# A change to a kernel

A Trainium2 kernel in raw Bass. Each change is traced through the code before it is run; then its result is given, and at the end why.

## The inputs

From the reference program:

~~~python
kernel_name = 'mk_adaln_attn_ffn_d1_seqx_r4_608ff7'
~~~

The reference program's inputs, by name, type and shape:

~~~text
x: float32 [64, 64, 512]
itok_B_0_7: int32 [64]
itok_B_0_6: int32 [64]
L0_cond_weights: float32 [8, 64, 64]
L0_attn_Wq: float32 [512, 2048]
L0_attn_Wk: float32 [512, 2048]
L0_attn_Wv: float32 [512, 2048]
L0_attn_Wb: float32 [512, 16]
L0_attn_bb: float32 [16]
L0_attn_Wg: float32 [512, 2048]
L0_attn_Wo: float32 [2048, 512]
L0_attn_qconv_w: float32 [2048, 4]
L0_attn_qconv_b: float32 [2048]
L0_attn_kconv_w: float32 [2048, 4]
L0_attn_kconv_b: float32 [2048]
L0_attn_qn_w: float32 [128]
L0_attn_qn_b: float32 [128]
L0_attn_kn_w: float32 [128]
L0_attn_kn_b: float32 [128]
L0_cond2_W: float32 [512, 512]
L0_cond2_A: float32 [8, 16, 512]
L0_cond2_Bm: float32 [8, 512, 16]
L0_cond2_scalings: float32 [8]
L0_ffn_weight: float32 [512, 512]
L0_ffn_bias: float32 [512]
~~~

## The kernel

This version passes the check below. Parts that the changes do not touch are left out, as marked.

~~~python
from contextlib import ExitStack
import concourse.bass as bass
from concourse import mybir
F32 = mybir.dt.float32
F32R = mybir.dt.float32r
BF16 = mybir.dt.bfloat16
I32 = mybir.dt.int32
ALU = mybir.AluOpType
ACT = mybir.ActivationFunctionType
AX = mybir.AxisListType
P = 128
LN_EPS = 1e-5
# ... lines 13 to 15 left out
SLOT_TILES = {
# ... lines 17 to 34 left out
    15: ([("v", 0, 3, 1), ("v", 0, 3, 2)],
         [("v", 0, 3, 3), ("cond", 1, None, 0), ("cond", 1, None, 1), ("cond", 1, None, 2), ("cond", 1, None, 3)]),
}
FIRST_TILES = {
    0: ([], [("ad", 0, None, 0)]),
# ... lines 40 to 46 stand in the diff
END_TILES = {
    0: ([("o", -1, 2, 0), ("o", -1, 2, 1)], [("o", -1, 2, 2), ("o", -1, 2, 3)]),
    4: ([("o", -1, 3, 0), ("o", -1, 3, 1), ("x2", -1, None, 0), ("o", -1, 3, 2), ("x2", -1, None, 1), ("o", -1, 3, 3)],
# ... lines 50 to 54 left out
}
NO_BANK = ("small", "quant", "ad", "gam")
SPLIT_PARTS = {0: [("v", 0), ("v", 1)], 1: [("v", 2), ("v", 3)], 4: [("v", 4), ("v", 5)], 5: [("v", 6), ("v", 7)],
# ... lines 58 to 64 stand in the diff
                   kconv_w, kconv_b, qn_w, qn_b, kn_w, kn_b, W2, A2, B2, scalings, ffn_w, ffn_b, out):
    B, L, D = x.shape
    H = Wb.shape[1]
    DK = Wq.shape[1] // H
    KC = D // P
    TOK = B * L
    GROUP = 512
    GROUPS = TOK // GROUP
    HT = GROUP // P
    ROWS = GROUP // L
    SET = 4
    SETS = H // SET
    UNITS = GROUPS * H
    HALF = GROUP // 2
    HROWS = ROWS // 2
    NAD, RANK = A2.shape[0], A2.shape[1]
# ... lines 81 to 86 stand in the diff
    w_heads = {n: w.rearrange("(k p) (h c) -> h p k c", p=P, c=P) for n, w in (("q", Wq), ("k", Wk), ("g", Wg))}
    wv_parts = Wv.rearrange("(k p) (s c) -> s k p c", p=P, s=SETS)
    wo_rows = Wo.rearrange("(h p) d -> h p d", p=P)
    keep_rows = nc.dram_tensor("keep_rows", [H, TOK], F32).ap()
    parts = {n: nc.dram_tensor(f"parts_{n}", [H, P, 2, 512], F32).ap() for n in "qkgvo"}
    parts_w2 = nc.dram_tensor("parts_w2", [KC, P, 2, 512], F32).ap()
    m_rows = nc.dram_tensor("m_rows", [4, GROUP], F32).ap()
    r_rows = nc.dram_tensor("r_rows", [4, GROUP], F32).ap()
    gamma_row = nc.dram_tensor("gamma_row", [D], F32).ap()
    with ExitStack() as ctx:
        def sb(name, shape, dt=F32):
            return ctx.enter_context(nc.sbuf_tensor(name, shape, dt))
# ... lines 99 to 108 left out
        y = {n: sb(f"y_{n}", [P, Y_RING, GROUP]) for n in "qk"}
        sq = {n: sb(f"sq_{n}", [P, 2, GROUP]) for n in "qk"}
        rstd = sb("rstd", [P, GROUP])
        keep = sb("keep", [P, 2, HALF])
        decay = sb("decay", [P, HALF])
        gt = sb("gt", [P, GT_RING, GROUP])
        rows_b = sb("rows_b", [P, 2, D])
        gamma_b, bias_b = rows_b[:, 0, :], rows_b[:, 1, :]
# ... lines 117 to 123 stand in the diff
        b_hi, b_lo = sb("b_hi", [P, D], F32R), sb("b_lo", [P, D], F32R)
        xam = sb("xam", [P, HALF])
        xam_hi, xam_lo = sb("xam_hi", [P, HALF], F32R), sb("xam_lo", [P, HALF], F32R)
        x2_hi, x2_lo = sb("x2_hi", [P, KC, HALF], F32R), sb("x2_lo", [P, KC, HALF], F32R)
        wb = sb("wb", [P, 2 * KC * H + P - H], F32R)
        ident = sb("ident", [P, P])
        ident_bf = sb("ident_bf", [P, P], BF16)
        ident_in = sb("ident_in", [P, HT, L])
        mean = sb("mean", [P, 32])
        conv = sb("conv", [P, 2, H, 5])
        ln = {"q": sb("ln_q", [P, 3]), "k": sb("ln_k", [P, 3])}
        bb_col = sb("bb_col", [H, 1])
        ad_scale = sb("ad_scale", [P, B])
        subj_row = sb("subj_row", [1, B], I32)
        cond_pair = sb("cond_pair", [P, HT, P])
        beta_tok = sb("beta_tok", [P, HT, H])
        eps_ln = sb("eps_ln", [P, 1])
        st = sb("st", [P, 12, HT])
        pj_a, pj_b = bank("pj_a"), bank("pj_b")
        stat = bank("stat")
        m0 = bank("m0")
        ring = [bank(f"ring{i}") for i in range(TILE_RING)]
# ... lines 146 to 157 stand in the diff
            var scores r_out r_in_q0 r_in_k0 r_in_q1 r_in_k1 weighed
            tap0_q tap0_k tap_q tap_k silu_q silu_k c_q c_k gated
            sq_q sq_k seed newton_a newton_b rr n_q n_k aff_q aff_k
            scanned og_odd oghi oglo ht_hi beta_done keep_done x2_hi xam_mul xam_hi xam_lo ssq absmax small
            row_seed qa qb quant biased scaled""".split()
        S = {n: sem(n) for n in names}
        def tiles_at(U, at):
# ... lines 165 to 173 left out
        for U in range(SLOTS):
# ... lines 175 to 178 left out
        def ring_bank(kind, n, t):
            return ring[ring_no[kind, n, t] % TILE_RING]
        def made(kind, n, t=0):
            no = ring_no[kind, n, t]
            return S[f"ring_mm{no % TILE_RING}"], no // TILE_RING + 1
        def taken(kind, n, t=0):
            no = ring_no[kind, n, t]
            return S[f"ring_free{no % TILE_RING}"], no // TILE_RING + 1
        def made_sem(kind, n, t=0):
            return made(kind, n, t)[0]
        def taken_sem(kind, n, t=0):
            return taken(kind, n, t)[0]
        def split_blocks(U):
# ... lines 192 to 198 stand in the diff
            if name in "qkg":
                return w_both[name][:, 0], w_both[name][:, 1]
            return w_big[name][:, 0, n % 4, :], w_big[name][:, 1, n % 4, :]
        def block_both(name, n):
            if name in "qkg":
                return w_both[name][:].rearrange("p t k c -> p t (k c)").bitcast(F32)
            return w_big[name][:, :, n % 4, :].bitcast(F32)
        def block_src(name, n):
            if name in "qkg":
                return w_heads[name][n]
            return wv_parts[n // 4, n % 4] if name == "v" else wo_rows[n]
        def raw_slot(name, no):
            t = raw[no % RAW_SLOTS]
            return t.rearrange("p (k c) -> p k c", k=KC) if name in "qkg" else t
# ... lines 213 to 221 left out
        def _(sp):
            def save(name, n):
                sp.dma_start(parts[name][n], block_both(name, n)).then_inc(S[f"saved_{name}"], 16)
            saved = [0]
            def save_splits(end):
                while saved[0] < end:
# ... lines 228 to 240 stand in the diff
                elif g > 1:
# ... lines 242 to 249 stand in the diff
                    sp.dma_start(cond_pair[at:at + L, b // 2, at:at + L], cond_w[subj]).then_inc(S["cond_in"], 16)
            def load_head(name, u):
# ... lines 252 to 254 left out
                sp.dma_start(block_both(name, u % H), parts[name][u % H]).then_inc(S[f"w{name}_in"], 16)
            def load_keep(u):
                g, h = divmod(u, H)
                if h == 0:
                    sp.wait_ge(S["keep_out"], 16 * (g + 1))
                if u > 1:
                    sp.wait_ge(S["scanned"], u - 1)
                rows = keep_rows[h:h + 1, g * GROUP:(g + 1) * GROUP].rearrange("o (i b t) -> o b i t", b=2, t=L)
                for b in range(2):
                    sp.dma_start(keep[b * L:(b + 1) * L, u % 2, :].rearrange("p (i t) -> p i t", t=L),
                                 rows[:, b].broadcast_to([L, HT, L])).then_inc(S[f"keep_in{u % 2}"], 16)
            def send_means(m):
                sp.wait_ge(S["mean_kept"], m + 1)
                for j in range(4 if m else 0):
                    sp.wait_ge(S[f"m_in_{'qk'[j % 2]}{j // 2}"], 16 * m)
                sp.dma_start(m_rows, rstd[0:P:32, :]).then_inc(S["m_out"], 16)
                sp.wait_ge(S["m_out"], 16 * (m + 1))
                for j in range(4):
                    x_ = "qk"[j % 2]
                    if m:
                        sp.wait_ge(S[f"n_{x_}"], 2 * m - 1 + j // 2)
                    sp.dma_start(sq[x_][:, j // 2, :], m_rows[j:j + 1, :].broadcast_to([P, GROUP])
                                 ).then_inc(S[f"m_in_{x_}{j // 2}"], 16)
            def send_rstd(m):
                sp.wait_ge(S["rr"], m + 1)
                for j in range(4 if m else 0):
                    sp.wait_ge(S[f"r_in_{'qk'[j % 2]}{j // 2}"], 16 * m)
                sp.dma_start(r_rows, rstd[0:P:32, :]).then_inc(S["r_out"], 16)
                sp.wait_ge(S["r_out"], 16 * (m + 1))
                for j in range(4):
                    x_ = "qk"[j % 2]
                    sp.dma_start(sq[x_][:, j // 2, :], r_rows[j:j + 1, :].broadcast_to([P, GROUP])
                                 ).then_inc(S[f"r_in_{x_}{j // 2}"], 16)
# ... lines 288 to 294 left out
            def load_o(s, part):
                if part == 0:
                    if s % SETS:
                        sp.wait_ge(*made("o", s - 1, HT - 1))
                    else:
                        sp.wait_ge(*made("h", s // SETS - 1, HT - 1))
                n = (s % SETS) * SET + part
                sp.dma_start(block_both("o", n), parts["o"][n]).then_inc(S["wo_in"], 16)
            def load_last_w2(part):
                if part == 0:
                    sp.wait_ge(*made("v", GROUPS * SETS - 1, HT - 1))
                sp.dma_start(block_both("v", part), parts_w2[part]).then_inc(S["wv_in"], 16)
            def load_w2(g, part):
                if part == 0:
                    sp.wait_ge(*made("o", SETS * g + SETS - 1, HT - 1))
                    if g == 0:
                        sp.wait_ge(S["saved_o"], 16 * H)
                        sp.wait_ge(S["w2_out"], 64)
# ... lines 313 to 332 stand in the diff
            def load_late():
                sp.dma_start(ad_src[:, 0:B].bitcast(I32), adapters.rearrange("(o b) -> o b", o=1).broadcast_to([P, B])
                             ).then_inc(S["late_in"], 16)
# ... lines 336 to 347 stand in the diff
                if h == (1 if g == GROUPS else 2) and g > 1:
                    for part in range(SET):
# ... lines 350 to 353 left out
                if U == UNITS:
                    for part in range(SET):
                        load_last_w2(part)
# ... lines 357 to 389 stand in the diff
                    sp.wait_ge(S["keep_done"], 2 * g + 2)
                    sp.dma_start(keep_rows[:, g * GROUP:(g + 1) * GROUP], keep_row_).then_inc(S["keep_out"], 16)
                if U == H + 4:
                    sp.wait_ge(S["w_split"], len(split_order))
                    sp.wait_ge(S["gamma_out"], 16)
                    sp.dma_start(gamma_b, gamma_row.rearrange("(o d) -> o d", o=1).broadcast_to([P, D])).then_inc(S["rows_in"], 16)
                    sp.dma_start(bias_b, ffn_b.rearrange("(o d) -> o d", o=1).broadcast_to([P, D])).then_inc(S["rows_in"], 16)
# ... lines 397 to 414 left out
        def _(pool):
# ... lines 416 to 432 left out
            def split_lo(block_):
                name, n = block_
                no = split_no[block_]
                hi, lo = block_tile(name, n)
                pool.wait_ge(S["w_hi_done"], no + 1)
                G.tensor_tensor(lo, raw_slot(name, no), hi.bitcast(F32), ALU.subtract).then_inc(S["w_split"], 1)
# ... lines 439 to 446 left out
            def affine(u):
                for x_ in "qk":
                    pool.wait_ge(S[f"n_{x_}"], u + 1)
                    c = y[x_][:, u % Y_RING, :]
                    G.tensor_scalar(c, c, ln[x_][:, 2:3], ln[x_][:, 1:2], ALU.mult, ALU.add).then_inc(S[f"aff_{x_}"], 1)
            def add_bias(g, t):
                if g == 0 and t == 0:
                    pool.wait_ge(S["rows_in"], 32)
                pool.wait_ge(*made("x2", g, t))
                a = acc[:, g % 2, t, :]
                G.tensor_tensor(a, a, bias_b, ALU.add).then_inc(S["biased"], 1)
            for b in split_blocks(-1):
                split_lo(b)
            for U in range(SLOTS):
                g, h = divmod(U, H)
                blocks = split_blocks(U) if U < H + 3 else []
                if 0 <= U - 5 < UNITS:
# ... lines 464 to 478 stand in the diff
                        add_bias(g - 1, t)
                elif h in (7, 9) and 1 <= g < GROUPS:
# ... lines 481 to 483 left out
        def _(dve):
            V = nc.vector
            count = [0]
            def step(ins):
                count[0] += 1
                ins.then_inc(S["setup_dve"], 1)
                dve.wait_ge(S["setup_dve"], count[0])
            dve.wait_ge(S["setup_pool"], 8)
            step(V.tensor_scalar(mean[:], ident[:, 0:32], 0.0, 1.0 / P, ALU.mult, ALU.add))
            step(V.tensor_copy(ident_bf[:], ident[:]))
            for t in range(HT):
# ... lines 495 to 505 stand in the diff
            late = [0]
            def late_step(ins):
                late[0] += 1
                ins.then_inc(S["late_dve"], 1)
                dve.wait_ge(S["late_dve"], late[0])
            def adapter_scales():
                dve.wait_ge(S["late_in"], 16 * LATE_LOADS)
                hot = st[:, 2:4, :].rearrange("p a b -> p (a b)")
                late_step(V.tensor_reduce(st[:, 4, 0:1], hot, AX.X, ALU.add))
                late_step(V.tensor_copy(ad_scale[:], ad_src[:, 0:B].bitcast(I32)))
                late_step(V.tensor_scalar(ad_scale[:], ad_scale[:], st[:, 4, 0:1], ad_src[:, 64:65], ALU.is_equal, ALU.mult))
            def split_setup(kind, t):
                dve.wait_ge(*made(kind, 0, t))
                bank_ = ring_bank(kind, 0, t)
                if kind == "sw":
# ... lines 521 to 530 stand in the diff
                assert late[0] == LATE_GAMMA
                late_step(V.tensor_scalar(st[:, 5, :], st[:, 1, :], FFN_EPS, None, ALU.add))
                late_step(V.reciprocal(st[:, 6, :], st[:, 5, :]))
                for t in range(KC):
                    f = ffn_src[:, t, :]
                    late_step(V.tensor_scalar(f, f, st[:, 6, t:t + 1], ROUND, ALU.mult, ALU.add))
                for t in range(KC):
                    f = ffn_src[:, t, :]
                    late_step(V.tensor_scalar(f, f, ROUND, 1.0, ALU.subtract, ALU.min))
                dve.wait_ge(*made("bt", 0))
                dve.wait_ge(S["keep_out"], 16)
# ... lines 542 to 544 left out
            def keep_ternary(t):
                dve.wait_ge(*made("st", 0, t))
                V.tensor_copy(tern[:, :, t * P:(t + 1) * P], ring_bank("st", 0, t)[:].bitcast(BF16)[:, 0:D]
                              .rearrange("p (k c) -> p k c", k=KC)).then_inc(taken_sem("st", 0, t), 1)
# ... lines 549 to 552 left out
                                ht_hi[:, :, t * P:(t + 1) * P].bitcast(F32), ALU.subtract).then_inc(taken_sem("cond", g, t), 1)
# ... lines 554 to 581 left out
            def x2_low(g, t):
                dve.wait_ge(S["x2_hi"], g * HT + t + 1)
                cols = slice(t % 2 * P, t % 2 * P + P)
# ... lines 585 to 623 left out
            def quantize(g, t):
                no = HT * g + t + 1
# ... lines 626 to 635 left out
            def scale_out(g, t):
                bank_ = ring_bank("f", g, t)
                dve.wait_ge(*made("f", g, t))
                if g == 0 and t == 0:
                    dve.wait_ge(S["rows_in"], 32)
# ... lines 641 to 645 left out
                V.tensor_tensor(a, a, bank_[:], ALU.add).then_inc(taken_sem("f", g, t), 1)
            def take(U, at):
                for kind, n, t in tiles_at(U, at):
                    if kind == "cond":
                        cond_lo(n, t)
                    elif kind == "ad":
                        adapter_scales()
                    elif kind in ("sa", "sb", "sw"):
# ... lines 654 to 659 stand in the diff
                        keep_row(n)
                    elif kind == "bt":
# ... lines 662 to 695 left out
            def newton(m):
# ... lines 697 to 702 left out
                V.scalar_tensor_tensor(out=rstd[:], in0=stat[:], scalar=3.0, in1=rstd[:], op0=ALU.subtract, op1=ALU.mult
                                       ).then_inc(S["rr"], 1)
            def normalise(u):
                for x_ in "qk":
                    dve.wait_ge(S[f"r_in_{x_}{u % 2}"], 16 * (u // 2 + 1))
                    c = y[x_][:, u % Y_RING, :]
                    V.tensor_tensor(c, c, sq[x_][:, u % 2, :], ALU.mult).then_inc(S[f"n_{x_}"], 1)
            def weigh(u):
                dve.wait_ge(S["scores"], u + 1)
                dve.wait_ge(S["scanned"], u + 1)
                V.tensor_tensor(decay[:], m0[:, 0:HALF], decay[:], ALU.mult).then_inc(S["weighed"], 1)
            def gate_out(u):
                dve.wait_ge(*made("pv", u))
                dve.wait_ge(S["gated"], u + 1)
                t = gt[:, u % GT_RING, :]
                for b, bank_ in enumerate((ring_bank("pv", u, 0), m0)):
                    th = even_odd(t, b)
                    V.tensor_tensor(th, bank_[:, 0:HALF].rearrange("p (i t) -> p i t", t=L), th, ALU.mult
# ... lines 721 to 726 stand in the diff
                if U % 2 == 0 and 4 <= U <= UNITS + 2:
                    normalise(U - 4)
                    normalise(U - 3)
                if U < UNITS:
                    taps("q", U)
                    taps("k", U)
                if U % 2 and 3 <= U <= UNITS + 1:
# ... lines 734 to 744 left out
        def _(act):
# ... lines 746 to 752 left out
            def split_hi(block_):
                name, n = block_
                no = split_no[block_]
                act.wait_ge(S[f"raw_in{no % RAW_SLOTS}"], 16 * (no // RAW_SLOTS + 1))
                if name in "qkg":
                    if n:
                        act.wait_ge(S[f"proj_{name}"], n)
                        act.wait_ge(S[f"saved_{name}"], 16 * n)
                else:
                    if n >= SET:
                        act.wait_ge(*made(name, n // SET - 1, HT - 1))
                        act.wait_ge(S[f"saved_{name}"], 16 * (n // SET * SET))
                    elif name == "o":
                        act.wait_ge(S["w2_out"], 64)
                A.activation(block_tile(name, n)[0], raw_slot(name, no), ACT.Identity).then_inc(S["w_hi_done"], 1)
# ... lines 768 to 789 left out
            def dense_out(g, t):
                bank_ = ring_bank("h", g, t)
# ... lines 792 to 804 left out
            def turned(g, t):
# ... lines 806 to 812 left out
            def take(U, at):
                for kind, n, t in tiles_at(U, at):
# ... lines 815 to 826 left out
                    elif kind == "xqt":
                        turned(n, t)
            def squares(x_, u):
                act.wait_ge(S[f"c_{x_}"], u + 1)
                A.activation(sq[x_][:, u % 2, :], y[x_][:, u % Y_RING, :], ACT.Square).then_inc(S[f"sq_{x_}"], 1)
            def keep_means(m):
                act.wait_ge(S["mean_made"], m + 1)
# ... lines 834 to 839 stand in the diff
                if u >= Y_RING:
                    act.wait_ge(S["scores"], u - Y_RING + 1)
                A.activation(y[x_][:, u % Y_RING, :], pj[x_][:], ACT.Identity, scale=conv[:, i, h, 3:4], bias=conv[:, i, h, 4:5]
                             ).then_inc(S[f"tap0_{x_}"], 1)
# ... lines 844 to 847 left out
            def seed(m):
                act.wait_ge(S["var"], m + 1)
                act.wait_ge(S["m_out"], 16 * (m + 1))
                A.activation(rstd[:], stat[:], ACT.Abs_reciprocal_sqrt, bias=eps_ln[:]).then_inc(S["seed"], 1)
            def gate(u):
# ... lines 853 to 855 left out
                A.activation(gt[:, u % GT_RING, :], pj["g"][:], ACT.Silu).then_inc(S["gated"], 1)
            def gated_hi(u):
                act.wait_ge(*taken("pv", u))
                act.wait_ge(S["og_odd"], u + 1)
# ... lines 860 to 871 stand in the diff
                    gated_hi(U - 5)
                if U < UNITS:
# ... lines 874 to 900 stand in the diff
                        squares("q", u)
                        squares("k", u)
                take(U, 1)
        @block.tensor
        def _(pe):
            T = nc.tensor
# ... lines 907 to 913 left out
            pe.wait_ge(S["setup_pool"], 2)
            def free_bank(kind, n, t=0):
                no = ring_no[kind, n, t]
                if no >= TILE_RING:
                    pe.wait_ge(S[f"ring_free{no % TILE_RING}"], no // TILE_RING)
# ... lines 919 to 925 stand in the diff
                                  cond_pair[:, t, :], start=True, stop=True)
# ... lines 927 to 932 stand in the diff
                      ).then_inc(made_sem("z", g), 1)
            def make_beta_columns(g):
                pe.wait_ge(*taken("z", g))
                free_bank("bt", g)
                for i in range(HT):
                    mm = T.transpose(ring_bank("bt", g, 0)[:, i * H:(i + 1) * H], beta_row[:, i * P:(i + 1) * P],
                                     ident[0:H, 0:H])
                mm.then_inc(made_sem("bt", g), 1)
            def make_v(s, t):
                if t == 0:
                    if s < SETS:
                        pe.wait_ge(S["w_split"], split_no["v", s * SET + 3] + 1)
# ... lines 945 to 947 left out
                cols = slice(t * P, (t + 1) * P)
                three(ring_bank("v", s, t)[:], [(ht_hi[:, k, cols], ht_lo[:, k, cols], w_big["v"][:, 0, k, :], w_big["v"][:, 1, k, :])
                                                for k in range(KC)]).then_inc(made_sem("v", s, t), 1)
            def make_o(s, t):
# ... lines 952 to 958 left out
                cols = slice(t * P, (t + 1) * P)
# ... lines 960 to 962 left out
            def turn_x2(g, t):
                pe.wait_ge(*taken("o", SETS * g + SETS - 1, t))
                free_bank("x2", g, t)
                for k in range(KC):
                    mm = T.transpose(ring_bank("x2", g, t)[:, k * P:(k + 1) * P], acc[:, g % 2, t, k * P:(k + 1) * P], ident[:])
# ... lines 968 to 973 left out
            def dense(g, t):
# ... lines 975 to 982 left out
                cols = slice(t % 2 * P, t % 2 * P + P)
# ... lines 984 to 987 left out
            def turn_xq(g, t):
                pe.wait_ge(S["quant"], HT * g + t + 1)
                free_bank("xqt", g, t)
                for k in range(KC):
                    mm = T.transpose(ring_bank("xqt", g, t)[:].bitcast(BF16)[:, k * P:(k + 1) * P],
                                     xq[:, t % 2, k * P:(k + 1) * P], ident_bf[:])
                mm.then_inc(made_sem("xqt", g, t), 1)
            def ffn(g, t):
                pe.wait_ge(*taken("xqt", g, t))
                free_bank("f", g, t)
                for k in range(KC):
                    mm = T.matmul(ring_bank("f", g, t)[:], xqt[:, t % 2, k * P:(k + 1) * P], tern[:, k, :],
                                  start=(k == 0), stop=(k == KC - 1))
                mm.then_inc(made_sem("f", g, t), 1)
            def turn_setup(kind, t):
                if kind == "sw":
                    pe.wait_ge(S["dense_in"], 16)
                elif kind == "st":
                    pe.wait_ge(S["late_dve"], LATE_TERN)
                else:
                    pe.wait_ge(S["late_in"], 16 * LATE_LOADS)
                free_bank(kind, 0, t)
                bank_ = ring_bank(kind, 0, t)
                for k in range(KC):
                    cols = slice(k * P, (k + 1) * P)
                    if kind == "st":
# ... lines 1014 to 1028 stand in the diff
                        make_beta_columns(n)
                    elif kind == "v":
                        make_v(n, t)
# ... lines 1032 to 1059 left out
            def means(m):
# ... lines 1061 to 1064 left out
                for j in range(4):
                    mm = T.matmul(stat[32 * j:32 * j + 32, :], mean[:], y["qk"[j % 2]][:, (2 * m + j // 2) % Y_RING, :],
                                  start=True, stop=True)
                mm.then_inc(S["mean_made"], 1)
            def variance(m):
# ... lines 1070 to 1072 left out
                for j in range(4):
                    mm = T.matmul(stat[32 * j:32 * j + 32, :], mean[:], sq["qk"[j % 2]][:, j // 2, :], start=True, stop=True)
                mm.then_inc(S["var"], 1)
            def score(u):
# ... lines 1077 to 1081 left out
                for b in range(ROWS):
                    cols, at = slice(b * L, (b + 1) * L), L * (b % 2)
                    mm = T.matmul(m0[at:at + L, b // 2 * L:(b // 2 + 1) * L], ck[:, cols], cq[:, cols], start=True, stop=True)
                mm.then_inc(S["scores"], 1)
            def attend(u):
                s, j = divmod(u, SET)
                pe.wait_ge(S["weighed"], u + 1)
                pe.wait_ge(*taken("v", s, HT - 1))
                free_bank("pv", u)
                for b in range(ROWS):
                    at, cols = L * (b % 2), slice(b // 2 * L, (b // 2 + 1) * L)
# ... lines 1093 to 1098 stand in the diff
            for U in range(SLOTS):
                if U < UNITS:
                    project("q", U)
                if U % 2 == 0 and 2 <= U <= UNITS:
                    means(U // 2 - 1)
                if U < UNITS:
# ... lines 1105 to 1131 left out
    for i, (shape, dtype) in enumerate(_OUTS):
# ... lines 1133 to 1137 left out
~~~

## The check

Each version is built for the chip and then run in the instruction-level simulator with its race detector on. The run must end, and the outputs must be finite and agree with the reference within bounds. A version can fail by a data race, a semaphore race, a deadlock, NaN or inf, wrong values, a read of memory that it has not written, or a refusal by the build. The simulator fills memory that was never written with NaN and refuses most reads of bytes that still belong to an earlier tile. The race detector takes semaphore waits and drains, with what follows from them, as order. Queue order serves between TensorE's matmuls and transposes, except in the row-tile case below; on another engine it does not order a compute instruction's write after an earlier compute instruction's read, whatever the distance. It also counts as data races, when nothing orders them, two engines on one PSUM bank and 32-partition quadrant, reads included; two matmuls from different row tiles of one tiling mode into one bank and quadrant; and two Pool instructions in which different Q7 cores both read or both write the same 16 partitions, the cores being counted from each operand's start partition. A wait on an engine's compute instruction covers its earlier compute instructions. Most reads of SBUF or PSUM bytes last written under another tensor's name are refused, padding included.

## Change 1, to the kernel above

~~~diff
--- before.py
+++ after.py
@@ -40,7 +40,7 @@
     1: ([("sa", 0, None, 0)], [("sb", 0, None, 0)]),
     2: ([], [("sw", 0, None, 0)]),
     3: ([], [("sw", 0, None, 1), ("gam", 0, None, 0)]),
-    4: ([("sw", 0, None, 2)], [("sw", 0, None, 3)]),
+    4: ([("sw", 0, None, 2), ("gr", 0, None, 0)], [("sw", 0, None, 3)]),
     5: ([("st", 0, None, 0)], [("st", 0, None, 1)]),
     6: ([("st", 0, None, 2)], [("st", 0, None, 3)]),
 }
@@ -58,7 +58,8 @@
                6: [("o", 0), ("o", 1)], 7: [("o", 2), ("o", 3)], 8: [("v", 8), ("v", 9)], 9: [("v", 10), ("v", 11)],
                12: [("o", 4), ("o", 5), ("o", 6), ("o", 7)], 13: [("v", 12), ("v", 13)], 14: [("v", 14), ("v", 15)],
                15: [("o", 8), ("o", 9), ("o", 10), ("o", 11)], 18: [("o", 12), ("o", 13), ("o", 14), ("o", 15)]}
-RAW_SLOTS = 4
+RAW_SLOTS = 5
+RAW_LEAD = 2
 SAVE_LAG = 3
 OG_RING, GT_RING, Y_RING, TILE_RING = 7, 5, 5, 4
 def adaln_attn_ffn(nc, x, subjects, adapters, cond_w, Wq, Wk, Wv, Wb, bb, Wg, Wo, qconv_w, qconv_b,
@@ -81,6 +82,7 @@
     PAIRS = HT // 2
     SMALL = 10
     SLOTS = UNITS + 5
+    ROWS_SP = H + 4
     assert DK == P and D == 512 and NAD * RANK == P and H == 16 and L == 64 and HT == 4 and D == SET * P
     x_rows = x.rearrange("b l d -> (b l) d").rearrange("(g i p) d -> g i p d", p=P, i=HT)
     out_rows = out.rearrange("b l d -> (b l) d").rearrange("(g i p) d -> g i p d", p=P, i=HT)
@@ -117,7 +119,7 @@
         tern = sb("tern", [P, KC, D], BF16)
         xq, xqt = sb("xq", [P, 2, D], BF16), sb("xqt", [P, 2, D], BF16)
         hb = sb("hb", [P, 2, D])
-        raw = [rows_b[:, 0, :], rows_b[:, 1, :], hb[:, 0, :], hb[:, 1, :]]
+        raw = [rows_b[:, 0, :], rows_b[:, 1, :], hb[:, 0, :], hb[:, 1, :], sb("raw", [P, D])[:]]
         beta_row = xq[0:H].rearrange("p a d -> p (a d)").bitcast(F32)
         keep_row_ = xqt[0:H].rearrange("p a d -> p (a d)").bitcast(F32)
         a_hi, a_lo = sb("a_hi", [P, KC, P], F32R), sb("a_lo", [P, KC, P], F32R)
@@ -146,12 +148,14 @@
         pj = {"q": pj_a, "k": pj_b, "g": pj_a}
         w2_src, ffn_src = acc[:, 1], v[:, 1]
         a_src, b_src, ad_src = v[:, 0, 2, :], v[:, 0, 3, :], decay
-        wb_raw = y["k"][:, 0, 0:KC * H].rearrange("p (k c) -> p k c", k=KC)
+        wb_raw = gt[:, 3, 0:KC * H].rearrange("p (k c) -> p k c", k=KC)
         sums_out = tern[:, 0:2, :].rearrange("p k d -> p (k d)").bitcast(F32)
-        TAB_LOADS, LATE_LOADS = 4 + 4 + 1, 1 + KC + 2
-        SETUP_DVE, LATE_GAMMA, LATE_TERN = 14, 8, 22
-        names = """tab_in late_in dense_in subj_in wb_in gamma_out w2_out setup_pool setup_dve setup_act late_dve
-            x_in cond_in raw_in0 raw_in1 raw_in2 raw_in3 keep_out keep_in0 keep_in1 rows_in out_done
+        conv_rows, small_rows = gt[0:H, 0:2, :], gt[0:H, 2, :]
+        gamma_cols = xam[0:KC, 0:P]
+        TAB_LOADS, LATE_LOADS = 4 + 4 + 1, 1 + 1 + 2
+        SETUP_DVE, LATE_GAMMA, LATE_TERN = 15, 8, 22
+        names = """tab_in turned c_first0 c_first1 c_first2 c_first3 late_in dense_in subj_in wb_in gamma_out w2_out setup_pool setup_dve setup_act late_dve
+            x_in cond_in raw_in0 raw_in1 raw_in2 raw_in3 raw_in4 keep_out keep_in0 keep_in1 rows_in out_done
             saved_q saved_k saved_g saved_v saved_o wq_in wk_in wg_in wv_in wo_in
             w_hi_done w_split ring_mm0 ring_mm1 ring_mm2 ring_mm3 ring_free0 ring_free1 ring_free2 ring_free3
             proj_q proj_k proj_g mean_made mean_kept m_out m_in_q0 m_in_k0 m_in_q1 m_in_k1
@@ -192,7 +196,7 @@
             if U < 0:
                 return [("q", 0), ("k", 0), ("g", 0)]
             own = [(n, U + 1) for n in "qkg"] if U + 1 < H else []
-            return own[:1] + SPLIT_PARTS.get(U, []) + own[1:]
+            return own[:2] + SPLIT_PARTS.get(U, []) + own[2:]
         split_order = [b for U in range(-1, H + 3) for b in split_blocks(U)]
         split_no = {b: n for n, b in enumerate(split_order)}
         def block_tile(name, n):
@@ -228,13 +232,15 @@
                     sp.wait_ge(S["w_split"], saved[0] + 1)
                     save(*split_order[saved[0]])
                     saved[0] += 1
-            def load_raw(block_):
-                name, n = block_
-                no = split_no[block_]
-                if no >= RAW_SLOTS:
-                    sp.wait_ge(S["w_split"], no - RAW_SLOTS + 1)
-                sp.dma_start(raw_slot(name, no), block_src(name, n)).then_inc(S[f"raw_in{no % RAW_SLOTS}"], 16)
-                save_splits(no - SAVE_LAG + 1)
+            loaded = [0]
+            def load_raws(end):
+                while loaded[0] < min(end, len(split_order)):
+                    no = loaded[0]
+                    if no >= RAW_SLOTS:
+                        sp.wait_ge(S["w_split"], no - RAW_SLOTS + 1)
+                    sp.dma_start(raw_slot(split_order[no][0], no), block_src(*split_order[no])
+                                 ).then_inc(S[f"raw_in{no % RAW_SLOTS}"], 16)
+                    loaded[0] += 1
             def load_x(g):
                 if g == 1:
                     sp.wait_ge(*made("sw", 0, KC - 1))
@@ -242,8 +248,7 @@
                     sp.wait_ge(S["out_done"], 16 * HT * (g - 1))
                 sp.dma_start(acc[:, g % 2], x_rows[g].rearrange("i p d -> p i d")).then_inc(S["x_in"], 16)
             def load_cond(g):
-                if g:
-                    sp.wait_ge(*made("cond", g - 1, HT - 1))
+                sp.wait_ge(*made("cond", g - 1, HT - 1))
                 for b in range(ROWS):
                     subj = sp.value_load(subj_row[0:1, bass.ds(g * ROWS + b, 1)], min_val=0, max_val=cond_w.shape[0] - 1)
                     at = L * (b % 2)
@@ -313,20 +318,15 @@
                 sp.dma_start(block_both("o", part), parts_w2[part]).then_inc(S["wo_in"], 16)
             sp.dma_start(subj_row[:], subjects.rearrange("(o b) -> o b", o=1)).then_inc(S["subj_in"], 16)
             load_x(0)
-            load_raw(split_order[0])
-            load_raw(split_order[1])
+            load_raws(2)
             sp.wait_ge(S["subj_in"], 16)
             sp.wait_ge(S["setup_pool"], 2)
-            load_cond(0)
-            for i, (cw, cb) in enumerate(((qconv_w, qconv_b), (kconv_w, kconv_b))):
-                sp.dma_start(conv[:, i, :, 0:4], cw.rearrange("(h p) t -> p h t", p=P)).then_inc(S["tab_in"], 16)
-                sp.dma_start(conv[:, i, :, 4:5], cb.rearrange("(h p o) -> p h o", p=P, o=1)).then_inc(S["tab_in"], 16)
+            for b in range(ROWS // 2):
+                subj = sp.value_load(subj_row[0:1, bass.ds(b, 1)], min_val=0, max_val=cond_w.shape[0] - 1)
+                at = L * (b % 2)
+                sp.dma_start(cond_pair[at:at + L, b // 2, at:at + L], cond_w[subj]).then_inc(S[f"c_first{b // 2}"], 16)
             sp.dma_start(wb_raw, Wb.rearrange("(k p) h -> p k h", p=P)).then_inc(S["wb_in"], 16)
-            load_raw(split_order[2])
-            for n, w, b in (("q", qn_w, qn_b), ("k", kn_w, kn_b)):
-                sp.dma_start(ln[n][:, 0:1], w.rearrange("(p o) -> p o", o=1)).then_inc(S["tab_in"], 16)
-                sp.dma_start(ln[n][:, 1:2], b.rearrange("(p o) -> p o", o=1)).then_inc(S["tab_in"], 16)
-            sp.dma_start(bb_col[:], bb.rearrange("(p o) -> p o", o=1)).then_inc(S["tab_in"], 16)
+            load_raws(3)
             def save_out(g, t):
                 sp.wait_ge(*taken("f", g, t))
                 sp.dma_start(out_rows[g, t], acc[:, g % 2, t, :]).then_inc(S["out_done"], 16)
@@ -336,12 +336,30 @@
                 sp.dma_start(ad_src[:, 64:65], scalings.rearrange("(n o u) -> n o u", o=1, u=1).broadcast_to([NAD, RANK, 1])
                              ).then_inc(S["late_in"], 16)
                 sp.dma_start(a_src, A2.rearrange("n r d -> (n r) d")).then_inc(S["late_in"], 16)
-                for t in range(KC):
-                    sp.dma_start(b_src[:, t * P:(t + 1) * P].rearrange("p (n r) -> p n r", n=NAD),
-                                 B2[:, t * P:(t + 1) * P, :].rearrange("n o r -> o n r")).then_inc(S["late_in"], 16)
+                sp.dma_start(b_src.rearrange("p (n c) -> p n c", n=NAD), B2.rearrange("n (p j) r -> p n (j r)", p=P)
+                             ).then_inc(S["late_in"], 16)
+            def split_traffic(U):
+                blocks = split_blocks(U)
+                for b in blocks:
+                    load_raws(split_no[b] + RAW_LEAD + 1)
+                    save_splits(split_no[b] - SAVE_LAG + 1)
+                if U == 0:
+                    load_late()
+                elif U == 1:
+                    sp.dma_start(w2_src, W2.rearrange("(t p) d -> p t d", p=P)).then_inc(S["dense_in"], 16)
+                elif U == 2:
+                    sp.wait_ge(S["dense_in"], 16)
+                    sp.dma_start(ffn_src, ffn_w.rearrange("(t p) d -> p t d", p=P)).then_inc(S["dense_in"], 16)
+                elif U == 5:
+                    sp.wait_ge(*taken("sw", 0, KC - 1))
+                    for k in range(KC):
+                        sp.dma_start(parts_w2[k], block_both("o", k)).then_inc(S["w2_out"], 16)
+                    sp.wait_ge(*taken("gr", 0))
+                    sp.dma_start(gamma_row.rearrange("(t p) -> t p", p=P), gamma_cols).then_inc(S["gamma_out"], 16)
+                if U in (H - 1, H + 2):
+                    save_splits(split_no[blocks[-1]] + 1)
             for U in range(SLOTS):
                 g, h = divmod(U, H)
-                first = U < H
                 if g < GROUPS and h in (0, 4) and g * SETS + h // 4 >= SETS:
                     for part in range(SET):
                         load_v(g * SETS + h // 4, part)
@@ -357,33 +375,18 @@
                 if h == 12 and 1 <= g < GROUPS:
                     for part in range(SET):
                         load_o(g * SETS + 1, part)
-                if first or U < H + 3:
-                    blocks = split_blocks(U)
-                    for b in blocks:
-                        load_raw(b)
-                    if U == 0:
-                        load_late()
-                    elif U == 1:
-                        sp.dma_start(w2_src, W2.rearrange("(t p) d -> p t d", p=P)).then_inc(S["dense_in"], 16)
-                    elif U == 2:
-                        sp.wait_ge(S["dense_in"], 16)
-                        sp.dma_start(ffn_src, ffn_w.rearrange("(t p) d -> p t d", p=P)).then_inc(S["dense_in"], 16)
-                    elif U == 5:
-                        sp.wait_ge(*taken("sw", 0, KC - 1))
-                        for k in range(KC):
-                            sp.dma_start(parts_w2[k], block_both("o", k)).then_inc(S["w2_out"], 16)
-                        sp.wait_ge(S["late_dve"], LATE_GAMMA)
-                        sp.dma_start(gamma_row.rearrange("(t p) -> p t", p=P), st[:, 1, :]).then_inc(S["gamma_out"], 16)
-                    if U in (H - 1, H + 2):
-                        save_splits(split_no[blocks[-1]] + 1)
+                if U < H:
+                    split_traffic(U)
                 if H <= U + 1 < UNITS:
                     load_head("q", U + 1)
-                if U % 2 == 0 and 2 <= U <= UNITS:
+                if U % 2 == 0 and ROWS_SP <= U <= UNITS:
                     send_means(U // 2 - 1)
                 if H <= U + 1 < UNITS:
                     load_head("k", U + 1)
-                if U % 2 and 3 <= U <= UNITS + 1:
+                if U % 2 and ROWS_SP <= U <= UNITS + 1:
                     send_rstd((U - 3) // 2)
+                if H <= U < H + 3:
+                    split_traffic(U)
                 if 0 <= U - 2 < UNITS:
                     load_keep(U - 2)
                 if h == 0 and g < GROUPS:
@@ -464,15 +467,19 @@
                     gated_lo(U - 5)
                 if U % 2 == 0 and 4 <= U <= UNITS + 2:
                     affine(U - 4)
+                for b in blocks:
+                    if b[0] == "q":
+                        split_lo(b)
+                if U % 2 == 0 and 4 <= U <= UNITS + 2:
                     affine(U - 3)
                 for b in blocks:
-                    if b[0] in "qvo":
+                    if b[0] == "k":
                         split_lo(b)
                 if U % 2 == 0 and 2 <= U <= UNITS:
                     centre_k(U - 2)
                     centre_k(U - 1)
                 for b in blocks:
-                    if b[0] in "kg":
+                    if b[0] in "vog":
                         split_lo(b)
                 if g == GROUPS and h == 4:
                     for t in range(HT):
@@ -495,11 +502,11 @@
                 for b in range(2):
                     half = slice(b * L, (b + 1) * L)
                     step(V.tensor_copy(ident_in[half, t, :], ident[half, half]))
-            dve.wait_ge(S["wb_in"], 16)
-            wb_pairs = wb[:, 0:2 * KC * H].rearrange("p (k t c) -> p k t c", k=KC, t=2)
-            step(V.tensor_copy(wb_pairs[:, :, 0, :], wb_raw))
-            step(V.tensor_tensor(wb_pairs[:, :, 1, :], wb_raw, wb_pairs[:, :, 0, :].bitcast(F32), ALU.subtract))
-            dve.wait_ge(S["tab_in"], 16 * TAB_LOADS)
+            dve.wait_ge(S["turned"], 1)
+            step(V.tensor_copy(conv[:].rearrange("p i h k -> p i k h"),
+                               stat[:, 0:10 * H].rearrange("p (i k h) -> p i k h", i=2, k=5)))
+            for i, n in enumerate("qk"):
+                step(V.tensor_copy(ln[n][:, 0:2], stat[:, 10 * H + 2 * i:10 * H + 2 * i + 2]))
             for n in "qk":
                 step(V.tensor_scalar(ln[n][:, 2:3], ln[n][:, 0:1], -0.5, None, ALU.mult))
             assert count[0] == SETUP_DVE, count[0]
@@ -521,10 +528,12 @@
                     hi, lo = w_big["o"][:, 0, t, :], w_big["o"][:, 1, t, :]
                 elif kind == "sa":
                     hi, lo = (w[:].rearrange("p k c -> p (k c)") for w in (a_hi, a_lo))
-                else:
-                    hi, lo = b_hi[:], b_lo[:]
-                late_step(V.tensor_copy(hi, bank_[:]))
-                V.tensor_tensor(lo, bank_[:], hi.bitcast(F32), ALU.subtract).then_inc(taken_sem(kind, 0, t), 1)
+                src = bank_[:]
+                if kind == "sb":
+                    hi, lo = (w[:].rearrange("q (p j) -> q j p", j=KC) for w in (b_hi, b_lo))
+                    src = src.rearrange("q (j p) -> q j p", j=KC)
+                late_step(V.tensor_copy(hi, src))
+                V.tensor_tensor(lo, src, hi.bitcast(F32), ALU.subtract).then_inc(taken_sem(kind, 0, t), 1)
             def ternary():
                 dve.wait_ge(S["setup_act"], 4)
                 late_step(V.tensor_scalar(st[:, 1, :], st[:, 0, :], 1.0 / D, None, ALU.mult))
@@ -654,6 +663,9 @@
                         split_setup(kind, t)
                     elif kind == "gam":
                         ternary()
+                    elif kind == "gr":
+                        dve.wait_ge(*made("gr", 0))
+                        V.tensor_copy(gamma_cols, ring_bank("gr", 0, 0)[0:KC, 0:P]).then_inc(taken_sem("gr", 0), 1)
                     elif kind == "st":
                         keep_ternary(t)
                     elif kind == "z":
@@ -721,6 +733,10 @@
                                     ).then_inc((taken_sem("pv", u), S["og_odd"])[b], 1)
             for t in range(HT):
                 cond_lo(0, t)
+            dve.wait_ge(S["wb_in"], 16)
+            wb_pairs = wb[:, 0:2 * KC * H].rearrange("p (k t c) -> p k t c", k=KC, t=2)
+            step(V.tensor_copy(wb_pairs[:, :, 0, :], wb_raw))
+            step(V.tensor_tensor(wb_pairs[:, :, 1, :], wb_raw, wb_pairs[:, :, 0, :].bitcast(F32), ALU.subtract))
             for U in range(SLOTS):
                 if 0 <= U - 4 < UNITS:
                     scan(U - 4)
@@ -834,6 +850,30 @@
                 if m:
                     act.wait_ge(S["r_out"], 16 * m)
                 A.activation(rstd[:], stat[:], ACT.Identity).then_inc(S["mean_kept"], 1)
+            def send_means(m):
+                act.wait_ge(S["mean_kept"], m + 1)
+                for j in range(4 if m else 0):
+                    act.wait_ge(S[f"m_in_{'qk'[j % 2]}{j // 2}"], 16 * m)
+                act.dma_start(m_rows, rstd[0:P:32, :]).then_inc(S["m_out"], 16)
+            def spread_means(m):
+                act.wait_ge(S["m_out"], 16 * (m + 1))
+                for j in range(4):
+                    x_ = "qk"[j % 2]
+                    if m:
+                        act.wait_ge(S[f"n_{x_}"], 2 * m - 1 + j // 2)
+                    act.dma_start(sq[x_][:, j // 2, :], m_rows[j:j + 1, :].broadcast_to([P, GROUP])
+                                  ).then_inc(S[f"m_in_{x_}{j // 2}"], 16)
+            def send_rstd(m):
+                act.wait_ge(S["rr"], m + 1)
+                for j in range(4 if m else 0):
+                    act.wait_ge(S[f"r_in_{'qk'[j % 2]}{j // 2}"], 16 * m)
+                act.dma_start(r_rows, rstd[0:P:32, :]).then_inc(S["r_out"], 16)
+            def spread_rstd(m):
+                act.wait_ge(S["r_out"], 16 * (m + 1))
+                for j in range(4):
+                    x_ = "qk"[j % 2]
+                    act.dma_start(sq[x_][:, j // 2, :], r_rows[j:j + 1, :].broadcast_to([P, GROUP])
+                                  ).then_inc(S[f"r_in_{x_}{j // 2}"], 16)
             def first_tap(x_, u):
                 i, h = "qk".index(x_), u % H
                 act.wait_ge(S[f"proj_{x_}"], u + 1)
@@ -860,12 +900,24 @@
                 if u >= OG_RING:
                     act.wait_ge(*made("o", (u - OG_RING) // SET, HT - 1))
                 A.activation(og_hi[:, u % OG_RING, :], gt[:, u % GT_RING, :], ACT.Identity).then_inc(S["oghi"], 1)
+            for i, (cw, cb) in enumerate(((qconv_w, qconv_b), (kconv_w, kconv_b))):
+                act.dma_start(conv_rows[:, i, :], cw.rearrange("(h p) t -> h (p t)", p=P)).then_inc(S["tab_in"], 16)
+                act.dma_start(small_rows[:, i * P:(i + 1) * P], cb.rearrange("(h p) -> h p", p=P)).then_inc(S["tab_in"], 16)
+            for i, w in enumerate((qn_w, qn_b, kn_w, kn_b)):
+                act.dma_start(small_rows[i:i + 1, 2 * P:3 * P], w.rearrange("(o p) -> o p", o=1)).then_inc(S["tab_in"], 16)
+            act.dma_start(bb_col[:], bb.rearrange("(p o) -> p o", o=1)).then_inc(S["tab_in"], 16)
+            act.wait_ge(S["subj_in"], 16)
+            act.wait_ge(S["setup_pool"], 2)
+            for b in range(ROWS // 2, ROWS):
+                subj = act.value_load(subj_row[0:1, bass.ds(b, 1)], min_val=0, max_val=cond_w.shape[0] - 1)
+                at = L * (b % 2)
+                act.dma_start(cond_pair[at:at + L, b // 2, at:at + L], cond_w[subj]).then_inc(S[f"c_first{b // 2}"], 16)
             split_hi(("q", 0))
             for t in range(HT):
                 cond_hi(0, t)
             split_hi(("k", 0))
             split_hi(("g", 0))
-            act.wait_ge(S["tab_in"], 16 * TAB_LOADS)
+            act.wait_ge(S["setup_dve"], SETUP_DVE)
             for U in range(SLOTS):
                 blocks = split_blocks(U) if U < H + 3 else []
                 if 0 <= U - 5 < UNITS:
@@ -874,27 +926,32 @@
                     first_tap("q", U)
                 if U % 2 == 0 and 2 <= U <= UNITS:
                     keep_means(U // 2 - 1)
-                if U < UNITS:
-                    first_tap("k", U)
-                if U % 2 and 3 <= U <= UNITS + 1:
-                    seed((U - 3) // 2)
+                    if U < ROWS_SP:
+                        send_means(U // 2 - 1)
                 for b in blocks:
                     if b[0] == "q":
                         split_hi(b)
                 if U < UNITS:
+                    first_tap("k", U)
+                if U % 2 == 0 and 2 <= U < ROWS_SP:
+                    spread_means(U // 2 - 1)
+                if U % 2 and 3 <= U <= UNITS + 1:
+                    seed((U - 3) // 2)
+                if U < UNITS:
                     silu("q", U)
                     silu("k", U)
+                if U % 2 and 3 <= U < ROWS_SP:
+                    send_rstd((U - 3) // 2)
                 take(U, 0)
-                for b in blocks:
-                    if b[0] in "vo":
-                        split_hi(b)
                 for b in blocks:
                     if b[0] == "k":
                         split_hi(b)
+                if U % 2 and 3 <= U < ROWS_SP:
+                    spread_rstd((U - 3) // 2)
                 if U < UNITS:
                     gate(U)
                 for b in blocks:
-                    if b[0] == "g":
+                    if b[0] in "vog":
                         split_hi(b)
                 if U % 2 == 0 and 2 <= U <= UNITS:
                     for u in (U - 2, U - 1):
@@ -919,7 +976,10 @@
             def make_cond(g, t):
                 if t == 0:
                     pe.wait_ge(S["x_in"], 16 * (g + 1))
-                    pe.wait_ge(S["cond_in"], 16 * ROWS * (g + 1))
+                    if g:
+                        pe.wait_ge(S["cond_in"], 16 * ROWS * g)
+                if g == 0:
+                    pe.wait_ge(S[f"c_first{t}"], 32)
                 free_bank("cond", g, t)
                 for k in range(KC):
                     mm = T.matmul(ring_bank("cond", g, t)[:, k * P:(k + 1) * P], acc[:, g % 2, t, k * P:(k + 1) * P],
@@ -927,6 +987,8 @@
                 mm.then_inc(made_sem("cond", g, t), 1)
             def make_z(g):
                 pe.wait_ge(*taken("cond", g, HT - 1))
+                if g == 0:
+                    pe.wait_ge(S["setup_dve"], SETUP_DVE + 2)
                 free_bank("z", g)
                 three(ring_bank("z", g, 0)[:], [(wb[:, 2 * H * k:2 * H * k + P], wb[:, 2 * H * k + H:2 * H * k + H + P],
                                                  ht_hi[:, k, :], ht_lo[:, k, :]) for k in range(KC)]
@@ -1014,15 +1076,23 @@
                         mm = T.transpose(bank_[:].bitcast(BF16)[:, cols], (xqt, xq)[t // 2][:, t % 2, cols], ident_bf[:])
                     elif kind == "sw":
                         mm = T.transpose(bank_[:, cols], w2_src[:, k, t * P:(t + 1) * P], ident[:])
+                    elif kind == "sa":
+                        mm = T.transpose(bank_[:, cols], a_src[:, cols], ident[:])
                     else:
-                        mm = T.transpose(bank_[:, cols], (a_src if kind == "sa" else b_src)[:, cols], ident[:])
+                        mm = T.transpose(bank_[:, cols], b_src.rearrange("p (n j r) -> p j n r", n=NAD, r=RANK)[:, k], ident[:])
                 mm.then_inc(made_sem(kind, 0, t), 1)
+            def turn_gamma():
+                pe.wait_ge(S["late_dve"], LATE_GAMMA)
+                free_bank("gr", 0)
+                T.transpose(ring_bank("gr", 0, 0)[0:KC, 0:P], st[:, 1, :], ident[:]).then_inc(made_sem("gr", 0), 1)
             def make(U, at):
                 for kind, n, t in tiles_at(U, at):
                     if kind == "cond":
                         make_cond(n, t)
                     elif kind in ("sa", "sb", "sw", "st"):
                         turn_setup(kind, t)
+                    elif kind == "gr":
+                        turn_gamma()
                     elif kind == "z":
                         make_z(n)
                     elif kind == "bt":
@@ -1093,6 +1163,13 @@
                     mm = T.matmul((ring_bank("pv", u, 0), m0)[b % 2][:, cols], v[at:at + L, s % 2, b // 2, j * P:(j + 1) * P],
                                   decay[at:at + L, cols], start=True, stop=True)
                 mm.then_inc(made_sem("pv", u), 1)
+            pe.wait_ge(S["tab_in"], 16 * TAB_LOADS)
+            for i in range(2):
+                for k in range(5):
+                    rows = (conv_rows[:, i, :].rearrange("h (p t) -> h t p", t=4)[:, k, :] if k < 4
+                            else small_rows[:, i * P:(i + 1) * P])
+                    T.transpose(stat[:, (5 * i + k) * H:(5 * i + k + 1) * H], rows, ident[0:H, 0:H])
+            T.transpose(stat[:, 10 * H:10 * H + 4], small_rows[0:4, 2 * P:3 * P], ident[0:4, 0:4]).then_inc(S["turned"], 1)
             for t in range(HT):
                 make_cond(0, t)
             pe.wait_ge(S["setup_dve"], SETUP_DVE)
~~~

### Trace

1. Hunks in order.
- FIRST_TILES slot 4 gains ring tile `gr`.
- RAW_SLOTS goes to 5 and RAW_LEAD is new. ROWS_SP = 20. A fifth raw buffer adds 2 KiB.
- wb_raw moves from y["k"] to gt[:,3]. conv_rows and small_rows lie in gt[0:16, 0:3], gamma_cols in xam[0:4, 0:128].
- LATE_LOADS becomes 4 and SETUP_DVE 15. Semaphores turned, c_first0..3 and raw_in4 are new.
- The split order becomes q, k, parts, g. The SP raw loads and first cond loads are rewritten. B2 arrives in one DMA, and gamma leaves as rows.
- SP's row traffic starts at slot 20. Pool's split order follows the new block order.
- DVE takes the tables from stat, and its wb split moves later. `sb` is permuted and a `gr` copy is added.
- ACT issues table loads, half of the first cond loads, and row traffic below slot 20.
- PE waits on c_first, transposes the tables into stat, and makes `gr`.

2. Setup counts. DVE does mean 1, ident_bf 2, eight ident_in copies 10, conv 11, two ln copies 13 and two ln products 15. The assert holds. The two wb steps later reach 16 and 17, and `make_z(0)` waits for `SETUP_DVE + 2` = 17. -style counts aside, `cond_lo(0,t)` comes before them and needs only make_cond and ACT's cond_hi, so there is no cycle.

3. Tables. ACT issues 2 conv, 2 bias, 4 norm and 1 bb load: nine DMAs, 144, which PE awaits. conv_rows is h (p t); slice k is [16,128] with step 4, and its transpose is [128,16] at column (5i+k)*16. DVE reads it as i k h into conv's i k h view, and indices agree. The last transpose fills columns 160..163 with qn_w, qn_b, kn_w, kn_b, and DVE takes 160:162 and 162:164. `turned` is on the last transpose, and the Trainium skill's TensorE page says matmuls complete in program order, so it covers the earlier ones. Removing ACT's tab_in wait leaves bb_col covered through setup_dve 15, turned and tab_in.

4. Who orders PE's `ident` read? PE has `pe.wait_ge(S["setup_pool"], 2)` before it; DVE waits for 8. The tab_in chain adds nothing about Pool. Formerly PE's first printed ident use came after setup_dve. Which Pool instruction finishes ident lies in the omitted Pool lines, so whether 2 covers it cannot be shown. SP's same threshold guards the cond_pair memset. This stays an open risk.

5. gt reuse. gate(0) to gate(2) overwrite the row tables after ACT's wait for setup_dve 15, which follows turned. gate(3) overwrites wb_raw. DVE's steps 16 and 17 precede its taps of slot 0, on which ACT's silu path depends. The first stat means come after PE's wait for 15, hence after DVE's reads. These close.

6. First cond loads. Each c_first{t} gets b = 2t and 2t+1, which is 32. SP handles t 0,1 and ACT t 2,3, each after setup_pool 2 and subj_in. For g = 1 cond_in counts 16*8*1, and load_cond waits for the previous group's last tile. Counts agree.

7. Split order. The initial q0,k0,g0 are blocks 0..2; slot 0 is q1 3, k1 4, v0 5, v1 6, g1 7. ACT does q, k, then "vog", and Pool the same, so w_hi_done and w_split follow split_order. raw_in at five slots: block 5 waits for w_split 1, which frees slot 0. Where only k and g lie between them, q(U+1) needs saved q(U), three blocks back. `save_splits(no - 2)` saves up to no-3, exactly that block. k and g match. Lead two waits for the split of block no-3, the same bound. No cycle.

8. Row traffic. ACT sends means m = 0..8 at slots 2..18 and rstd m = 0..8 at 3..19; SP starts with m = 9 at 20 and 21. At m = 9 SP waits for m_in and r_in of 144, so increments from the two queues are ordered. Could ACT block? In slot 4, spread_means(1) needs n ≥ 1 and 2, from normalise(0) and (1), which need r_in from ACT's slot 3. In slot 3, send_rstd(0) waits for rr, made from a seed issued earlier in that slot. ACT's q split comes before spread_means, so Pool's q split does not stall affine(U-3).

9. Pool centre_k against splits. ACT's k split follows silu and precedes squares. Pool does its k split, then centre_k, then "vog"; ACT issues "vog" before squares, which wait on c_k. At slot 14, v14 and v15 wait for gate(14) and centre_k(12),(13), whose means were spread early in the slot. No ring is visible.

10. B2. b_src[p] holds n, j, r with output row 4p+j. Transpose k gives bank column 128k+p, and `"q (p j) -> q j p"` writes it to 4p+k. The values are right. The operand is [128, NAD, RANK] with two free dims, expressible in the 4-D patterns of the Trainium skill's SBUF page. LATE_LOADS counts adapters, scalings, A and B: four.

11. gamma. Late steps are 3 + sa + sb + sw0 + sw1 = 7, and st[:,1,:] is 8. PE waits for 8 in slot 4, transposes [128,4] to [4,128] in its own ring bank, DVE copies it out to SBUF, and SP sends it in slot 5 after taken("gr"). The matching t p layout is right. Does a later xam write race with that DMA read? SP waits gamma_out at slot 20, and SP's later head loads feed PE's projections. The first xam writer is in omitted lines; closing depends on its slot.

12. Space grows by 2 KiB; the total cannot be formed from the printed declarations.

13. Weighing. No printed line fails with certainty. The riskiest new access is PE's ident read behind `pe.wait_ge(S["setup_pool"], 2)`; if that threshold does not cover ident, a data race appears first. Next is gamma_cols in xam. Counts, layouts and queue handovers close, so a pass is forecast with reserve.

Verdict before the run: it passes the check (chance of passing: 62 in 100).

### Result

The version was refused by the build.

~~~text
AssertionError: matmul: the stationary operand (lhsT) lowers to [[4096, 128], [64, 8], [1, 16]], which must be a [K, M] pattern with exactly one free dimension (got 3 dims including the partition dim); slice or rearrange lhsT so its free dims merge (the compiler back end: "RHS AP can only have one free dimension")
  line 961, in adaln_attn_ffn: @block.tensor
  line 1190, in _: make(U, 1)
  line 1093, in make: turn_setup(kind, t)
  line 1082, in turn_setup: mm = T.transpose(bank_[:, cols], b_src.rearrange("p (n j r) -> p j n r", n=NAD, r=RANK)[:, k], ident[:])
~~~

## Trying a fix

The message refuses the stationary operand of the `sb` transpose: 128 partitions with pitch 4096, then [64, 8] and [1, 16]. Step 10 built this operand but took it for expressible. The new `b_src` row is n, j, r with NAD = 8, KC = 4 values of j and RANK = 16. Fixing j leaves 8 runs of 16 elements, one run every 4 * 16 = 64. Since 64 is not 16, n and r cannot merge, and lhsT allows one free dimension. The single B2 load and the matching PE slice set this off. A repair must keep n and r adjacent for each j. Loading each j into its own 128 columns does so with three-dimensional transfers, without another buffer or DVE step. Output row 4p+j, and hence the `sb` permutation, stay. LATE_LOADS must then count adapters, scalings, A2 and KC loads. The other new transposes, of the tables and of gamma, have one free dimension.

~~~diff
--- before.py
+++ after.py
@@ -153,5 +153,5 @@
         conv_rows, small_rows = gt[0:H, 0:2, :], gt[0:H, 2, :]
         gamma_cols = xam[0:KC, 0:P]
-        TAB_LOADS, LATE_LOADS = 4 + 4 + 1, 1 + 1 + 2
+        TAB_LOADS, LATE_LOADS = 4 + 4 + 1, 1 + KC + 2
         SETUP_DVE, LATE_GAMMA, LATE_TERN = 15, 8, 22
         names = """tab_in turned c_first0 c_first1 c_first2 c_first3 late_in dense_in subj_in wb_in gamma_out w2_out setup_pool setup_dve setup_act late_dve
@@ -337,6 +337,7 @@
                              ).then_inc(S["late_in"], 16)
                 sp.dma_start(a_src, A2.rearrange("n r d -> (n r) d")).then_inc(S["late_in"], 16)
-                sp.dma_start(b_src.rearrange("p (n c) -> p n c", n=NAD), B2.rearrange("n (p j) r -> p n (j r)", p=P)
-                             ).then_inc(S["late_in"], 16)
+                for t in range(KC):
+                    sp.dma_start(b_src[:, t * P:(t + 1) * P].rearrange("p (n r) -> p n r", n=NAD),
+                                 B2.rearrange("n (p j) r -> j p n r", p=P)[t]).then_inc(S["late_in"], 16)
             def split_traffic(U):
                 blocks = split_blocks(U)
@@ -1080,5 +1081,5 @@
                         mm = T.transpose(bank_[:, cols], a_src[:, cols], ident[:])
                     else:
-                        mm = T.transpose(bank_[:, cols], b_src.rearrange("p (n j r) -> p j n r", n=NAD, r=RANK)[:, k], ident[:])
+                        mm = T.transpose(bank_[:, cols], b_src[:, cols], ident[:])
                 mm.then_inc(made_sem(kind, 0, t), 1)
             def turn_gamma():
~~~

Each `b_src[:, cols]` is now 128 adjacent elements in n, r order, so lhsT has one free dimension. Bank column 128k+p still stands for output row 4p+k, which the split puts in place. Seven late loads give a count of 112, matching LATE_LOADS = 7, and no space is added. What remains is what the build refusal hid: PE's early `ident` read behind `setup_pool` 2, the reuse of `gt` and `xam`, and the new row traffic. Chance of passing: 66 in 100.

The patched version failed with a data race.

~~~text
RaceCondition: Single-core race (core 0)
READ(ident) without proper synchronization with prior op WRITE(ident) which is Pool instruction #10, but this READ is only synchronized with Pool instructions through #6.
Prior Instruction I-4160 :  PL TensorScalarAffineSelect out=[dt.float32@ident_set:[[128, 128], [1, 128]]] in=[R[Pool_val_1065353216_4161], dt.float32@ident_set:[[128, 128], [1, 128]]] base=0 pattern=[[-1, 128]] channel_multiplier=1 compare_op=AluOpType.not_equal fill_value=nan  update:S[setup_pool]++1
Current Instruction I-15461 :  PE Matmult wait:S[tab_in]>=144 out=[dt.float32@stat_set:[[512, 128], [1, 16]]] in=[dt.float32@ident_set:[[128, 16], [1, 16]], dt.float32@gt_set:[[2560, 16], [4, 128]]] start_tensor_calc=True stop_tensor_calc=True is_transpose=True tile_size=(32, 128) tile_position=(0, 0) 
~~~

### A second try, on top of the first

The first try removed the refused operand; the build now completes, and the race that the refusal hid shows. The current instruction is PE's first table transpose: it waits for `tab_in` 144, reads `ident` on 16 partitions and writes `stat`. The prior one is Pool instruction #10, which writes `ident`, while PE is ordered only through Pool's #6. Step 4 left this open: PE's earlier wait for `setup_pool` 2 does not reach the `ident` write, and table DMAs wait for no Pool work. Adding transposes ahead of PE's `setup_dve` wait set it off. A repair needs PE to wait for Pool's later setup. DVE reads `ident` directly behind `setup_pool` 8, so PE takes that threshold before the transposes. A likely second lack of order is at `xam`: the first writer is left out, so DVE's first `x2_low` gets a `gamma_out` wait.

~~~diff
--- before.py
+++ after.py
@@ -591,4 +591,6 @@
                 V.tensor_tensor(a, a, ring_bank("o", s, t)[:], ALU.add).then_inc(taken_sem("o", s, t), 1)
             def x2_low(g, t):
+                if g == 0 and t == 0:
+                    dve.wait_ge(S["gamma_out"], 16)
                 dve.wait_ge(S["x2_hi"], g * HT + t + 1)
                 cols = slice(t % 2 * P, t % 2 * P + P)
@@ -1165,4 +1167,5 @@
                                   decay[at:at + L, cols], start=True, stop=True)
                 mm.then_inc(made_sem("pv", u), 1)
+            pe.wait_ge(S["setup_pool"], 8)
             pe.wait_ge(S["tab_in"], 16 * TAB_LOADS)
             for i in range(2):
~~~

The threshold 8 already orders DVE's `ident` reads, and PE formerly reached it through `setup_dve`, so Pool's setup should not depend on PE and no cycle arises. All later PE reads of `ident` follow this wait. SP issues the gamma DMA in slot 5, well before `x2_low` in slot 20 or later, so that wait can end. No count or space changes. Hidden races over `gt` or in ACT's row traffic remain the main risk. Chance of passing: 69 in 100.

The patched version passed the check.

The run confirms that both the refusal and the `ident` race are gone; the patched version was not run on a chip. The patch cures both faults. It gives up the single B2 load: `b_src` is again filled by KC transfers. Threshold 8 may order more than `ident` needs. The `gamma_out` wait guessed at the left-out `xam` writer, so its need is not proven. Whether `x2_low` comes before the first `xam` write cannot be shown from the printed lines either.

## Why change 1 failed

The rule that decides the refusal comes from the message: the stationary operand may have one free dimension. Before the change each transpose took 128 adjacent elements of `b_src`, so it held.

The second fault is a missing order between engines. The overview of the Trainium skill says that engines run in parallel and synchronize only through semaphores. A wait on a Pool count covers the Pool work up to that count, and arrived table DMAs say nothing of Pool. Formerly PE's printed `ident` reads came after its wait for `setup_dve`, and DVE's steps start behind `setup_pool` 8, so the order reached PE through DVE.

On a chip. The build refuses this version, so no program exists and nothing reaches a chip.

The trace in hindsight. Step 10 went wrong. It called the operand legal by the 4-D patterns of the Trainium skill's SBUF page, a limit of operand encoding in general, and never asked which operand of the matmul a transpose input becomes. The Trainium skill's TensorE page gives the transpose as `out = in.T @ identity` and a matmul as `lhsT.T @ rhs`, so the input is `lhsT`. The two free dims were countable beforehand, and the replaced form `(a_src if kind == "sa" else b_src)[:, cols]` had a single run.

Step 4 asked the right question and left it open. The run of the first try answered it: the threshold 2 does race. That step already saw that the DMA chain adds nothing about Pool and that DVE waits for 8, and this was ground enough to weigh the race more heavily. Step 13 ranked it first among the risks, yet forecast a pass.

Step 11 left the first `xam` writer open. The patched version waits for `gamma_out` there, so its pass does not show whether the order was lacking. The printed setup counts of step 2 and the nine table DMAs of step 3 hold.

To carry over. When a change gives a TensorE transpose a rearranged input, treat that input as the stationary operand, write out its [step, count] pairs and check that its free dims merge into one; the general 4-D pattern limit does not settle it. When a change moves an engine's first read of a setup tensor ahead of a wait, find anew the wait that covers that tensor's last writer.
